# A change to a kernel

A Trainium2 kernel in raw Bass. Each change is traced through the code before it is run; then its result is given, and at the end why.

## The inputs

From the reference program:

~~~python
kernel_name = 'mk_adaln_ffn_d2_seqx_r8_590d56'
~~~

The reference program's inputs, by name, type and shape:

~~~text
x: float32 [16, 128, 256]
cond_2048: float32 [16, 256]
L0_cond_Wq: float32 [128, 128]
L0_cond_Wo: float32 [128, 128]
L0_ffn_lut: float32 [16]
L0_ffn_gate_idx: int32 [688, 256]
L0_ffn_up_idx: int32 [688, 256]
L0_ffn_down_idx: int32 [256, 688]
L1_cond_W_emb: float32 [256, 512]
L1_cond_b_emb: float32 [512]
L1_cond_g_norm: float32 [256]
L1_cond_W_qkv: float32 [256, 768]
L1_cond_g_q: float32 [16]
L1_cond_g_k: float32 [16]
L1_cond_W_out: float32 [256, 256]
L1_ffn_Wr: float32 [256, 4]
L1_ffn_br: float32 [4]
L1_ffn_Wg: float32 [4, 256, 1024]
L1_ffn_Wu: float32 [4, 256, 1024]
L1_ffn_Wd: float32 [4, 1024, 256]
~~~

## The kernel

This version passes the check below. Parts that the changes do not touch are left out, as marked.

~~~python
from contextlib import ExitStack
import numpy as np
import concourse.bass as bass
from concourse import mybir
F32 = mybir.dt.float32
BF16 = mybir.dt.bfloat16
I32 = mybir.dt.int32
ALU = mybir.AluOpType
ACT = mybir.ActivationFunctionType
AX = mybir.AxisListType
P = 128
B, D, T = 16, 128, 256
KT = T // P
H0, DK0 = 8, 16
PAIRS = H0 // 2
SCALE0 = DK0 ** -0.5
INTER = 688
MT = -(-INTER // P)
MLAST = INTER - (MT - 1) * P
LUT = 16
H1, DK1 = 16, 16
EPS = 1e-6
E, FF = 4, 1024
FT = FF // P
TOK = B * D
CH = 512
TPC = CH // P
SLOTS = TOK // P + E - 1
ROW = 2 * T + 2
NEG = 1e30
DUMMY = 2 * TOK
GCOLS = KT * INTER
WCOLS = 2 * GCOLS + MT * T
LCH = B
LW = WCOLS // LCH
C_ID, C_TRI, C_SQ, C_SK, C_EV, C_ROWS = 0, P, 2 * P, 2 * P + 1, 2 * P + 2, 2 * P + 3
HS = 32
GROUP = P // HS
RSQRT = 0x5f3759df
NEWTON = 3
C_N = C_ROWS + SLOTS
def constants():
    c = np.zeros((P, C_N), np.float32)
    p = np.arange(P)
    c[:, C_ID:C_ID + P] = np.eye(P)
    c[:, C_TRI:C_TRI + P] = p[:, None] < p[None, :]
    slot, r = p % 64 // 16, p % 64
    c[:, C_SQ] = np.where((slot == 2) | (r == 50), -1, 0)
    c[:, C_SK] = np.where(slot == 1, -1, np.where((r == 48) | (r == 49), 1, 0))
    c[:, C_EV] = (r == 48) | (r == 49)
    c[:, C_ROWS:] = np.arange(SLOTS)
    return c
def program(nc, x, cond, condT, consts, wqT, woT, lut, idx_all, w_emb, b_emb, g_norm, w_qkv, g_q, g_k,
            w_out, w_outT, w_r, b_r, w_g, w_u, w_d, out, routed):
    with ExitStack() as ctx:
        def sb(name, shape, dt=F32):
            return ctx.enter_context(nc.sbuf_tensor(name, shape, dt))
        def sem(name):
            return ctx.enter_context(nc.semaphore(name))
        PA, PB, PC, PD = (ctx.enter_context(nc.psum_tensor(n, [P, 1024], F32)) for n in ("PA", "PB", "PC", "PD"))
        cst = sb("cst", [P, C_N])
        ident = cst[:, C_ID:C_ID + P]
        identb = sb("identb", [P, P], BF16)
        ones = sb("ones", [P, P])
        ck = sb("ck", [P, KT, B])
        rows = sb("rows", [P, B, ROW])
        HALF = E * KT * FF
        arena = sb("arena", [P, 3 * HALF])
        at = [0]
        def f32(*shape):
            n = int(np.prod(shape))
            v = arena[:, at[0]:at[0] + n]
            at[0] += n
            return v
        def bf(*shape):
            n = int(np.prod(shape)) // 2
            v = arena[:, at[0]:at[0] + n].bitcast(BF16)
            at[0] += n
            return v
        def hi_lo(k):
            v = arena[:, k * HALF:(k + 1) * HALF].bitcast(BF16)
            return v[:, 0:HALF], v[:, HALF:2 * HALF]
        (wg_hi, wg_lo), (wu_hi, wu_lo), (wd_hi, wd_lo) = hi_lo(0), hi_lo(1), hi_lo(2)
        xall = f32(B, T).rearrange("p (b t) -> p b t", b=B)
        mk = f32(B, T).rearrange("p (b t) -> p b t", b=B)
        c_hi = bf(KT, TOK).rearrange("p (k t) -> p k t", k=KT)
        c_lo = bf(KT, TOK).rearrange("p (k t) -> p k t", k=KT)
        w0_hi, w0_lo = bf(WCOLS), bf(WCOLS)
        at_lookup = at[0]
        idx = f32(LW).bitcast(I32)
        bit = f32(2, 4, LW).bitcast(I32).rearrange("p (a n c) -> p a n c", a=2, n=4)
        pick = f32(2, LUT // 2, LW).rearrange("p (a n c) -> p a n c", a=2, n=LUT // 2)
        at[0] = at_lookup
        h_hi = bf(MT, CH).rearrange("p (m t) -> p m t", m=MT)
        h_lo = bf(MT, CH).rearrange("p (m t) -> p m t", m=MT)
        assert max(at[0], at_lookup + (9 + LUT) * LW) <= 3 * HALF
        def w0(w, which, kt, m):
            o = which * GCOLS + kt * INTER + m * P
            return w[:, o:o + P]
        def w0d(w, m):
            n = P if m < MT - 1 else MLAST
            o = 2 * GCOLS + m * T
            return w[0:n, o:o + T]
        SMALL = 5248
# ... lines 105 to 127 left out
        A = part([P, PAIRS * T], BF16)
# ... lines 129 to 136 left out
        wst = sb("wst", [P, 3, FF])
# ... lines 138 to 178 left out
        wz = sb("wz", [P, 1])
# ... lines 180 to 203 left out
        S = {}
        def new(*names):
            for n in names:
                S[n] = sem("s_" + n)
        new("x", "mk", "x_rest", "mk_rest", "cst", "ck", "wq", "lut", "small3", "wqkv", "idx", "pad", "scat", "ones", "init", "wq3", "kprep",
            "lutd", "bit", "entry", "pick", "w0h", "w0l",
            "xm", "xs0", "xs1", "absent", "pq", "a", "q32", "qk", "kh", "kk", "sa", "max", "mc", "mt", "q2", "st", "ex", "v", "vu", "ctx", "cq", "rd", "cn", "ct",
            "wo", "c", "ch", "cl",
            "g", "sil", "u", "hf", "hh", "hl", "dn", "x1",
            "w2a", "w2r", "w2", "emb", "gcol", "gg", "gb", "gmx",
            "ssq", "rstd", "nwx", "xr", "xt3", "xnT", "qkv", "sq", "raw", "mean", "ms", "nw", "qkn", "qg", "h4", "l4",
            "qT", "qTe", "kTe", "s3", "e3", "v1", "c3", "cq1", "rd3", "on", "oT", "t3", "te3", "lg",
            "wst0", "wst1", "wst2", "wsh0", "wsh1", "wsh2", "wsl0", "wsl1", "wsl2",
            "rv", "r", "rx", "rp", "tok", "te", "slot", "rows",
            "xld0", "xld1", "res0", "res1", "tT", "th", "tl", "gu", "gs", "uu", "hm", "hT", "hTh", "hTl", "y", "yo", "so0", "so1", "idn")
        def unless_first(engine, semaphore, count):
            if not (isinstance(count, int) and count <= 0):
                engine.wait_ge(semaphore, count)
        block = ctx.enter_context(nc.Block())
        LAST = B - 1
        U = B // 2
        @block.sync
        def _(sp):
            first, rest = slice(0, 2), slice(2, B)
            masks = cond.rearrange("(o b) t -> o b t", o=1).broadcast_to([P, B, T])
            sp.dma_start(xall[:, first], x[first].rearrange("b d t -> d b t")).then_inc(S["x"], 16)
            sp.dma_start(mk[:, first], masks[:, first]).then_inc(S["mk"], 16)
            sp.dma_start(wq1[:], wqT).then_inc(S["wq"], 16)
            sp.dma_start(cst[:], consts).then_inc(S["cst"], 16)
            sp.dma_start(wo1[:], woT).then_inc(S["wq"], 16)
            sp.dma_start(xall[:, rest], x[rest].rearrange("b d t -> d b t")).then_inc(S["x_rest"], 16)
            sp.dma_start(mk[:, rest], masks[:, rest]).then_inc(S["mk_rest"], 16)
            def load_x(b, par):
                sp.dma_start(xs[:, par, :], x[bass.ds(b, 1)].rearrange("b d t -> d (b t)")).then_inc(S[f"xs{par}"], 16)
            def load_index(i):
                sp.wait_ge(S["bit"], 4 * i)
                sp.dma_start(idx, idx_all[:, bass.ds(i * LW, LW)]).then_inc(S["idx"], 16)
            def load_next(i, par):
                load_index(i + 1)
                sp.wait_ge(S["v"], i)
                load_x(i + 1, 1 - par)
            sp.dma_start(idx, idx_all[:, 0:LW]).then_inc(S["idx"], 16)
            load_x(0, 0)
            load_x(1, 1)
            load_index(1)
            with sp.Fori(1, U) as u:
                load_next(2 * u - 1, 1)
                load_next(2 * u, 0)
            sp.wait_ge(S["x1"], B)
            sp.wait_ge(S["pad"], 16 * SLOTS)
            def weight_pieces(u):
                for n, w in enumerate((w_g, w_u, w_d)):
                    unless_first(sp, S[f"wsl{n}"], u)
                    sp.dma_start(wst[:, n, :], w[:, bass.ds(u * FF, FF)]).then_inc(S[f"wst{n}"], 16)
            weight_pieces(0)
            with sp.Fori(1, U) as u:
                weight_pieces(u)
            sp.wait_ge(S["scat"], 16 * B)
            def load_input(j):
                if j >= 2:
                    sp.wait_ge(S["tT"], j - 1)
                sp.dma_start(xin[:, j % 2, :], routed[j * P:(j + 1) * P, 0:T]).then_inc(S[f"xld{j % 2}"], 16)
            load_input(0)
            for j in range(SLOTS):
                if j + 1 < SLOTS:
                    load_input(j + 1)
                if j >= 2:
                    sp.wait_ge(S["yo"], j - 1)
                    sp.wait_ge(S["idn"], j - 1)
                sp.dma_start(xres[:, j % 2, :], routed[j * P:(j + 1) * P, T:ROW]).then_inc(S[f"res{j % 2}"], 16)
        @block.gpsimd
        def _(pool):
            nc.gpsimd.memset(ones[:], 1.0).then_inc(S["ones"], 1)
            nc.gpsimd.memset(wz[:], 0.0).then_inc(S["ones"], 1)
            nc.gpsimd.memset(pad, 0.0).then_inc(S["ones"], 1)
            nc.gpsimd.iota(rows[:, :, ROW - 1:ROW].bitcast(I32), pattern=[[P, B], [0, 1]], base=0,
                           channel_multiplier=1).then_inc(S["tok"], 1)
            pool.wait_ge(S["ones"], 3)
            nc.gpsimd.memset(pad[:, ROW - 1:ROW].bitcast(I32), DUMMY).then_inc(S["ones"], 1)
            def table_parts(c, par):
                pool.wait_ge(S["pick"], 3 * c + 3)
                o = bass.ds(c * LW, LW)
                nc.gpsimd.tensor_tensor(w0_hi[:, o], pick[:, par, 0, :], wz[:].broadcast_to([P, LW]), ALU.add).then_inc(S["w0h"], 1)
                pool.wait_ge(S["w0h"], c + 1)
                nc.gpsimd.tensor_tensor(w0_lo[:, o], pick[:, par, 0, :], w0_hi[:, o], ALU.subtract).then_inc(S["w0l"], 1)
            def context_parts(b):
                pool.wait_ge(S["c"], b + 1)
                o = bass.ds(b * P, P)
                c32 = c_out.rearrange("p (k t) -> p k t", k=KT)
                nc.gpsimd.tensor_tensor(c_hi[:, :, o], c32, wz[:].unsqueeze(2).broadcast_to([P, KT, P]), ALU.add
                                        ).then_inc(S["ch"], 1)
                pool.wait_ge(S["ch"], b + 1)
                nc.gpsimd.tensor_tensor(c_lo[:, :, o], c32, c_hi[:, :, o], ALU.subtract).then_inc(S["cl"], 1)
            def projected(b, par):
                nc.gpsimd.tensor_tensor(xm[:, par, :].unsqueeze(1), xall[:, bass.ds(b, 1), :], mk[:, bass.ds(b, 1), :],
                                        ALU.mult).then_inc(S["xm"], 1)
                nc.gpsimd.tensor_tensor(absent[0:1, par, :].unsqueeze(1), ones[0:1, 0:1].unsqueeze(1).broadcast_to([1, 1, T]),
                                        mk[0:1, bass.ds(b, 1), :], ALU.subtract).then_inc(S["xm"], 1)
            def keys(b, par, n):
                if n == 0 and not (isinstance(b, int) and b < 2):
                    pool.wait_ge(S["st"], 8 * (b - 1))
                o = slice(n * 512, (n + 1) * 512)
                pool.wait_ge(S["a"], 2 * b + n + 1)
                nc.gpsimd.tensor_tensor(ks[:, par, o], A[:, o], cst[:, C_SK:C_SK + 1].broadcast_to([P, 512]), ALU.mult
                                        ).then_inc(S["kh"], 1)
                pool.wait_ge(S["q32"], 2 * b + n + 1)
                pool.wait_ge(S["kh"], 2 * b + n + 1)
                nc.gpsimd.tensor_tensor(ks[:, par, o], ks[:, par, o], q32[:, o], ALU.add).then_inc(S["kk"], 1)
            def body(i, par, before=True, after=2):
                if after >= 2:
                    pool.wait_ge(S["pq"], 2 * i + 2)
                    projected(i + 2, par)
                if after >= 1:
                    keys(i + 1, 1 - par, 0)
                if before:
                    context_parts(i - 2)
                table_parts(i - 1, 1 - par)
                if after >= 1:
                    keys(i + 1, 1 - par, 1)
            pool.wait_ge(S["x"], 16)
            pool.wait_ge(S["mk"], 16)
            projected(0, 0)
            nc.gpsimd.memset(vu[:], 1.0).then_inc(S["ones"], 1)
            projected(1, 1)
            pool.wait_ge(S["cst"], 16)
# ... lines 329 to 337 left out
            with pool.Fori(1, U - 2) as u:
                body(2 * u + 1, 1)
                body(2 * u + 2, 0)
            body(LAST - 2, 1)
            body(LAST - 1, 0, after=1)
            body(LAST, 1, after=0)
            context_parts(LAST - 1)
            table_parts(LAST, 1)
            context_parts(LAST)
            pool.wait_ge(S["ones"], 5)
            for j in range(SLOTS):
                pool.dma_start(routed[j * P:(j + 1) * P, :], pad).then_inc(S["pad"], 16)
            def split(n, dst_hi, dst_lo, u):
                pool.wait_ge(S[f"wst{n}"], 16 * (u + 1))
                o = bass.ds(u * FF, FF)
                nc.gpsimd.tensor_tensor(dst_hi[:, o], wst[:, n, :], wz[:].broadcast_to([P, FF]), ALU.add).then_inc(S[f"wsh{n}"], 1)
                pool.wait_ge(S[f"wsh{n}"], u + 1)
                nc.gpsimd.tensor_tensor(dst_lo[:, o], wst[:, n, :], dst_hi[:, o], ALU.subtract).then_inc(S[f"wsl{n}"], 1)
            pool.wait_ge(S["x1"], B)
            with pool.Fori(0, U) as u:
                split(0, wg_hi, wg_lo, u)
                split(1, wu_hi, wu_lo, u)
                split(2, wd_hi, wd_lo, u)
            pool.wait_ge(S["pad"], 16 * SLOTS)
            pool.wait_ge(S["slot"], 1)
            pool.wait_ge(S["rows"], 1)
            pool.wait_ge(S["tok"], 1)
            for j in range(B):
                pool.indirect_dma_start(routed, bass.IndirectOffsetOnAxis(ap=slot[:, j:j + 1], axis=0),
                                        rows[:, j, :], None).then_inc(S["scat"], 16)
            for j in range(SLOTS):
                pool.wait_ge(S["yo"], j + 1)
                pool.wait_ge(S["idn"], j + 1)
                pool.indirect_dma_start(out, bass.IndirectOffsetOnAxis(ap=tokn[:, j % 2:j % 2 + 1], axis=0),
                                        yo[:, j % 2, :], None, bounds_check=TOK - 1,
                                        oob_is_err=False).then_inc(S[f"so{j % 2}"], 16)
            for j in range(2):
                pool.wait_ge(S[f"so{j}"], 16 * ((SLOTS - j + 1) // 2))
        @block.scalar
        def _(act):
            act.dma_start(ck[:], condT).then_inc(S["ck"], 16)
            act.dma_start(lutb[:], lut.broadcast_to([P, LUT])).then_inc(S["lut"], 16)
            for dst, src in ((wemb[:], w_emb.rearrange("(k p) n -> p k n", p=P)), (bemb[:], b_emb), (gnorm[:], g_norm),
                             (gqk[:, 0, :], g_q.broadcast_to([P, DK1])), (gqk[:, 1, :], g_k.broadcast_to([P, DK1])),
# ... lines 382 to 386 left out
            def fixed():
                act.wait_ge(S["cst"], 16)
            fixed()
            def round_q(b, n):
                o = slice(n * 512, (n + 1) * 512)
                act.wait_ge(S["pq"], 2 * b + n + 1)
                unless_first(act, S["qk"], 2 * b)
                unless_first(act, S["kk"], 2 * b)
                nc.scalar.activation(A[:, o], PA[:, o], ACT.Identity, bias=cst[:, C_EV:C_EV + 1]).then_inc(S["a"], 1)
                nc.scalar.copy(q32[:, o], PA[:, o]).then_inc(S["q32"], 1)
            def values(b, par):
                act.wait_ge(S["v"], b + 1)
                if not (isinstance(b, int) and b < 2):
                    act.wait_ge(S["ctx"], b - 1)
                nc.scalar.copy(vu[:, par, :, :, 0:DK0], PD[:, 0:T].rearrange("p (k h d) -> p k h d", k=KT, h=H0)
                               ).then_inc(S["vu"], 1)
            def exps(b, c):
                unless_first(act, S["ctx"], b)
                for s in range(2):
                    act.wait_ge(S["st"], 8 * b + 2 * c + s + 1)
                    o = slice(s * 512, (s + 1) * 512)
                    nc.scalar.activation(probs[:, c, o], PC[:, o], ACT.Exp, scale=SCALE0).then_inc(S["ex"], 1)
            def context_out(b):
                act.wait_ge(S["wo"], b + 1)
                unless_first(act, S["cl"], b)
                nc.scalar.copy(c_out, PD[:, 512:512 + T]).then_inc(S["c"], 1)
            def entries(c, par, part):
                act.wait_ge(S["bit"], 4 * c + 4)
                if not (isinstance(c, int) and c < 2):
                    act.wait_ge(S["w0l"], c - 1)
                for j in range(2 * part, 2 * part + 2):
                    nc.scalar.activation(pick[:, par, j, :], bit[:, par, 0, :], ACT.Identity, scale=lutd[:, j:j + 1],
                                         bias=lutb[:, 2 * j:2 * j + 1]).then_inc(S["entry"], 1)
# ... lines 420 to 425 left out
            for part_ in range(4):
                entries(0, 0, part_)
            def body(i, par, before=True, after=True):
                exps(i - 1, 0)
                values(i - 1, 1 - par)
# ... lines 431 to 456 left out
            def sum_squares(b):
                act.wait_ge(S["x1"], b + 1)
                unless_first(act, S["ssq"], b)
                fixed()
                nc.scalar.activation(sqx[:].unsqueeze(1), rows[:, bass.ds(b, 1), T:2 * T], ACT.Square,
                                     scale=T ** -0.5, accum_out=ssq[:, bass.ds(b, 1)]).then_inc(S["ssq"], 1)
            def gate_chunk(c, before=True):
                for m in range(MT):
                    if m == MT // 2 and before:
# ... lines 466 to 483 left out
            def scaled(b):
                unless_first(act, S["xt3"], b)
                fixed()
                nc.scalar.activation(xr.unsqueeze(1), rows[:, bass.ds(b, 1), T:2 * T], ACT.Copy, scale=rstd[:, bass.ds(b, 1)]
                                     ).then_inc(S["xr"], 1)
            def modulated(b):
                act.wait_ge(S["xt3"], b + 1)
                unless_first(act, S["qkv"], 2 * b)
                fixed()
                for kt in range(KT):
                    nc.scalar.activation(xnT[:, kt, :], PB[:, 512 + kt * P:512 + (kt + 1) * P], ACT.Identity,
                                         scale=gcol[:, kt, bass.ds(b, 1)], bias=scol[:, kt, bass.ds(b, 1)]).then_inc(S["xnT"], 1)
            def squares(b):
                act.wait_ge(S["qkv"], 2 * b + 1)
                unless_first(act, S["mean"], b)
                nc.scalar.activation(sq, PB[:, 0:512], ACT.Square, scale=DK1 ** -0.5).then_inc(S["sq"], 1)
                unless_first(act, S["qkn"], 2 * b)
                nc.scalar.copy(qk_raw.rearrange("p a h d -> p (a h d)"), PB[:, 0:512]).then_inc(S["raw"], 1)
            def values1(b, par):
                act.wait_ge(S["qkv"], 2 * b + 2)
                if not (isinstance(b, int) and b < 2):
                    act.wait_ge(S["c3"], b - 1)
                nc.scalar.copy(v1[:, par, :, 0:DK1], PB[:, 512:512 + T].rearrange("p (h d) -> p h d", h=H1)
                               ).then_inc(S["v1"], 1)
            def high_parts(b):
                act.wait_ge(S["qg"], b + 1)
                unless_first(act, S["qT"], 2 * b)
                unless_first(act, S["l4"], 2 * b)
                nc.scalar.copy(q4[:, :, 0:2, :], qk[:, 0].unsqueeze(2).broadcast_to([P, H1, 2, DK1])).then_inc(S["h4"], 1)
                act.wait_ge(S["qkn"], 2 * b + 2)
                nc.scalar.copy(k4[:, :, 0::2, :], qk[:, 1].unsqueeze(2).broadcast_to([P, H1, 2, DK1])).then_inc(S["h4"], 1)
            def exps1(b, par, c):
                act.wait_ge(S["s3"], 2 * b + c + 1)
                if not (isinstance(b, int) and b < 2):
                    act.wait_ge(S["c3"], b - 1)
                nc.scalar.activation(probs[:, 2 * par + c, :], PA[:], ACT.Exp, scale=DK1 ** -0.5, bias=gb[:]
                                     ).then_inc(S["e3"], 1)
            def qT_out(b):
                act.wait_ge(S["qT"], 2 * b + 1)
                unless_first(act, S["s3"], 2 * b)
                nc.scalar.copy(qT, PC[:, 0:512].bitcast(BF16)).then_inc(S["qTe"], 1)
            def result(b):
                act.wait_ge(S["t3"], b + 1)
                fixed()
                nc.scalar.copy(rows[:, bass.ds(b, 1), 0:T], PD[:, 512:512 + T].unsqueeze(1)).then_inc(S["te3"], 1)
# ... lines 529 to 531 left out
            def body1(i, par, before=True, after=2):
                if before:
                    result(i - 2)
                if after:
                    squares(i + 1)
                qT_out(i)
                if after >= 2:
                    scaled(i + 2)
                exps1(i, par, 0)
                if after:
                    values1(i + 1, 1 - par)
                if after >= 2:
                    modulated(i + 2)
                exps1(i, par, 1)
                if after:
                    high_parts(i + 1)
# ... lines 548 to 565 left out
            def x_high(j, par):
                act.wait_ge(S["tT"], j + 1)
                nc.scalar.copy(xT_hi[:, par, :], PD[:, 0:T]).then_inc(S["th"], 1)
            def gate(j):
                act.wait_ge(S["gu"], j + 1)
                unless_first(act, S["hm"], j)
                nc.scalar.activation(gs, PA[:], ACT.Silu).then_inc(S["gs"], 1)
            def h_high(j):
                act.wait_ge(S["hT"], j + 1)
                unless_first(act, S["y"], j)
                nc.scalar.copy(hT_hi, PC[:]).then_inc(S["hTh"], 1)
            def tile(j, par, more=True):
                h_high(j - 1)
                gate(j)
                if more:
                    x_high(j + 1, 1 - par)
# ... lines 582 to 593 left out
        def _(pe):
# ... lines 595 to 601 left out
            def project(b, par, pr):
                if pr == 0:
                    pe.wait_ge(S["xm"], 2 * b + 2)
                    unless_first(pe, S["q32"], 2 * b)
                mm(PA[:, pr * T:(pr + 1) * T], wq3[:, pr].rearrange("p a b c -> p (a b c)"), xm[:, par, :], start=True, stop=False)
                ins = mm(PA[:, pr * T:(pr + 1) * T], absent_row[:], absent[0:1, par, :], start=False, stop=True)
                if pr % 2:
                    ins.then_inc(S["pq"], 1)
            def project_v(b, par, half):
                pe.wait_ge(S[f"xs{par}"], 16 * (half + 1))
                unless_first(pe, S["cq"], b)
                for kt in range(KT):
                    ins = mm(PD[:, kt * P:(kt + 1) * P], xs[:, par, kt * P:(kt + 1) * P], wq1[:], start=True, stop=True)
                ins.then_inc(S["v"], 1)
            def scores(b, par, c, s):
                pe.wait_ge(S["qk"], 2 * b + 1 + c // 2)
                pe.wait_ge(S["kk"], 2 * b + 1 + c // 2)
                unless_first(pe, S["max"], 8 * b + 2 * c + s - 1)
                r = slice(64 * s, 64 * s + 64)
                for qt in range(KT):
                    ins = mm(PB[:, s * 512 + qt * T:s * 512 + (qt + 1) * T],
                             qs[r, par, c * T + qt * P:c * T + (qt + 1) * P], ks[r, par, c * T:(c + 1) * T],
                             start=True, stop=True)
                ins.then_inc(S["sa"], 1)
# ... lines 626 to 636 left out
            def contexts(b, par):
                pe.wait_ge(S["vu"], b + 1)
                pe.wait_ge(S["ex"], 8 * b + 8)
                for s in range(2):
                    for kt in range(KT):
                        for pr in range(PAIRS):
                            o = s * 512 + (pr % 2) * T
                            ins = mm(PD[pr * HS:(pr + 1) * HS, s * T:(s + 1) * T], vu[:, par, kt, 2 * pr + s, :],
                                     probs[:, (pr // 2) * KT + kt, o:o + T], start=(kt == 0), stop=(kt == KT - 1))
                ins.then_inc(S["ctx"], 1)
            def max_rows(b):
                pe.wait_ge(S["mc"], 3 * b + 3)
                if not (isinstance(b, int) and b < 2):
                    pe.wait_ge(S["c"], b - 1)
                M = PD[:, 512:1024].bitcast(BF16)
                for pr in range(PAIRS):
                    for qt in range(KT):
                        ins = pe.transpose(M[:, pr * T + qt * P:pr * T + (qt + 1) * P], mcol[:, qt, pr, :], identb[:])
                ins.then_inc(S["mt"], 1)
            def outputs0(b):
                pe.wait_ge(S["ct"], b + 1)
                pe.wait_ge(S["q2"], min(b + 2, B) if isinstance(b, int) else b + 2)
                if isinstance(b, int) and b == LAST:
                    pe.wait_ge(S["c"], LAST)
                for qt in range(KT):
                    ins = mm(PD[:, 512 + qt * P:512 + (qt + 1) * P], cT[:, qt * P:(qt + 1) * P], wo1[:], start=True, stop=True)
                ins.then_inc(S["wo"], 1)
# ... lines 664 to 718 left out
                def up(m):
                    for which, bank, done in ((0, PA, "g"), (1, PB, "u")):
                        unless_first(pe, S["hf"], MT * c + max(m - 1, 0))
                        o = bank[:, (m % 2) * 512:(m % 2 + 1) * 512]
                        k = 0
                        for kt in range(KT):
                            for w, v in ((w0_hi, c_hi), (w0_hi, c_lo), (w0_lo, c_hi)):
                                ins = mm(o, w0(w, which, kt, m), v[:, kt, tok], start=(k == 0), stop=(k == 3 * KT - 1))
                                k += 1
                        ins.then_inc(S[done], 1)
# ... lines 729 to 758 left out
            def turn_x(b):
                pe.wait_ge(S["xr"], b + 1)
                unless_first(pe, S["v1"], b)
                for kt in range(KT):
                    ins = pe.transpose(PB[:, 512 + kt * P:512 + (kt + 1) * P], xr[:, kt * P:(kt + 1) * P], ident)
                ins.then_inc(S["xt3"], 1)
            def queries_keys(b):
                pe.wait_ge(S["xnT"], 2 * b + 2)
                unless_first(pe, S["raw"], b)
                for kt in range(KT):
                    ins = mm(PB[:, 0:512], xnT[:, kt, :], wqkv[:, kt, 0:512], start=(kt == 0), stop=(kt == KT - 1))
                ins.then_inc(S["qkv"], 1)
            def values1(b):
                pe.wait_ge(S["xnT"], 2 * b + 2)
                for kt in range(KT):
                    ins = mm(PB[:, 512:512 + T], xnT[:, kt, :], wqkv[:, kt, 512:768], start=(kt == 0), stop=(kt == KT - 1))
                ins.then_inc(S["qkv"], 1)
            def turn(b):
                for n, (src, done) in enumerate(((q4, "qTe"), (k4, "kTe"))):
                    pe.wait_ge(S["l4"], 2 * b + n + 1)
                    unless_first(pe, S[done], b)
                    bank = PC[:, n * 512:(n + 1) * 512].bitcast(BF16)
                    for pr in range(H1 // 2):
                        ins = pe.transpose(bank[:, pr * P:(pr + 1) * P],
                                           src[:, 2 * pr:2 * pr + 2].rearrange("p h s d -> p (h s d)"), identb[:])
                    ins.then_inc(S["qT"], 1)
# ... lines 785 to 806 left out
            def outputs(b):
                pe.wait_ge(S["oT"], b + 1)
                unless_first(pe, S["lg"], b)
                unless_first(pe, S["te3"], b)
                for kt in range(KT):
                    ins = mm(PD[:, 512:512 + T + E], oT[:, kt, :], w2[:, kt, :], start=(kt == 0), stop=(kt == KT - 1))
                ins.then_inc(S["t3"], 1)
            def body1(i, par, before=True, after=2):
                if after >= 1:
                    queries_keys(i + 1)
                turn(i)
                if before:
                    contexts1(i - 1, 1 - par)
                scores1(i, 0)
                if after >= 1:
                    values1(i + 1)
                if after >= 2:
                    turn_x(i + 2)
                scores1(i, 1)
                if before:
                    outputs(i - 1)
# ... lines 828 to 833 left out
            with pe.Fori(1, U - 1) as u:
                body1(2 * u, 0)
                body1(2 * u + 1, 1)
            body1(LAST - 1, 0, after=1)
            body1(LAST, 1, after=0)
            contexts1(LAST, 1)
            outputs(LAST)
            pe.wait_ge(S["r"], 1)
            flat = oh[:].rearrange("p b e -> p (b e)")
            mm(PA[:, 0:B * E], cst[:, C_TRI:C_TRI + P], flat, start=True, stop=True)
            mm(PB[:, 0:B * E], ones[:], flat, start=True, stop=True).then_inc(S["rp"], 1)
            for n in range(3):
                pe.wait_ge(S[f"wsl{n}"], U)
            pe.wait_ge(S["te"], 1)
            def tile_in(j, half, par):
                pe.wait_ge(S[f"xld{par}"], 16 * (half + 1))
                unless_first(pe, S["tl"], j)
                for kt in range(KT):
                    ins = pe.transpose(PD[:, kt * P:(kt + 1) * P], xin[:, par, kt * P:(kt + 1) * P], ident)
                ins.then_inc(S["tT"], 1)
            def gate_up(j, par, e, bank, w_hi, w_lo, free, done):
                pe.wait_ge(S["tl"], j + 1)
                unless_first(pe, S[free], j)
                for n in range(2):
                    k = 0
# ... lines 859 to 865 left out
            def turn_h(j):
                pe.wait_ge(S["hm"], j + 1)
                unless_first(pe, S["hTl"], j)
                for f in range(FT):
                    ins = pe.transpose(PC[:, f * P:(f + 1) * P], hh[:, f * P:(f + 1) * P], ident)
                ins.then_inc(S["hT"], 1)
# ... lines 872 to 882 left out
            def expert_of(j):
                return pe.value_load(te[0:1, bass.ds(j, 1)], min_val=0, max_val=E - 1)
            def tile(j, half, par, more=True):
                gate_up(j, par, expert_of(j), PA, wg_hi, wg_lo, "gs", "gu")
                turn_h(j - 1)
                gate_up(j, par, expert_of(j), PB, wu_hi, wu_lo, "hm", "uu")
                if more:
                    tile_in(j + 1, half + par, 1 - par)
                down(j - 1, expert_of(j - 1))
# ... lines 892 to 905 left out
        def _(dve):
# ... lines 907 to 921 left out
            pairs = lutb[:].rearrange("p (j t) -> p j t", t=2)
            v.tensor_tensor(lutd[:], pairs[:, :, 1], pairs[:, :, 0], ALU.subtract).then_inc(S["lutd"], 1)
            dve.wait_ge(S["kprep"], 1)
            def bits(c, par):
                dve.wait_ge(S["idx"], 16 * c + 16)
                if not (isinstance(c, int) and c < 2):
                    dve.wait_ge(S["pick"], 3 * (c - 1))
                    dve.wait_ge(S["entry"], 8 * (c - 1))
                for n in range(4):
                    v.tensor_scalar(bit[:, par, n, :], idx, 1 << n, None, ALU.bitwise_and).then_inc(S["bit"], 1)
            def select(par, n):
                step = 1 << n
                k = (LUT // 2) // step
                tree = pick[:, par].rearrange("p (k s) c -> p k s c", k=k)
                v.copy_predicated(tree[:, :, 0, :], bit[:, par, n, :].unsqueeze(1).broadcast_to([P, k, LW]),
                                  tree[:, :, step // 2, :]).then_inc(S["pick"], 1)
            def stack(b, par):
                if not (isinstance(b, int) and b < 2):
                    dve.wait_ge(S["st"], 8 * (b - 1))
                for n in range(2):
                    dve.wait_ge(S["q32"], 2 * b + n + 1)
                    o = slice(n * 512, (n + 1) * 512)
                    v.scalar_tensor_tensor(out=qs[:, par, o], in0=A[:, o], scalar=cst[:, C_SQ:C_SQ + 1], in1=q32[:, o],
                                           op0=ALU.mult, op1=ALU.add).then_inc(S["qk"], 1)
            def maxima(b, piece=None, par=0, before=False):
                for c in range(4):
                    for s in range(2):
# ... lines 949 to 956 left out
                        v.tensor_reduce(nmax[:, c, s, :], PB[:, s * 512:(s + 1) * 512].rearrange("p (a k) -> p a k", k=T),
                                        AX.X, ALU.max, negate=True).then_inc(S["max"], 1)
                        if before and 2 * c + s < 3:
                            normalise(b - 2, 2 * c + s + 1)
# ... lines 961 to 966 left out
                dve.wait_ge(S["mc"], 3 * b + 1)
                v.tensor_tensor(cols[:, :, :, :, 49], nmax[:], cols[:, :, :, :, 48], ALU.subtract).then_inc(S["mc"], 1)
                v.tensor_copy(mcol[:, :, :, 50::64].rearrange("p q r s -> p q (r s)"),
                              nbig[:, :, bass.ds(b, 1)].broadcast_to([P, KT, 2 * PAIRS])).then_inc(S["mc"], 1)
            def add_max(b, par):
                dve.wait_ge(S["mt"], b + 1)
                v.tensor_tensor(qs[:, par, :], PD[:, 512:1024].bitcast(BF16), qs[:, par, :], ALU.add).then_inc(S["q2"], 1)
# ... lines 974 to 990 left out
            def body(i, par, before=True, after=True):
                if before:
                    normalise(i - 2, 0)
                maxima(i, i - 1, 1 - par, before)
                if after:
                    bits(i + 1, 1 - par)
                    stack(i + 1, 1 - par)
                add_max(i, par)
# ... lines 999 to 1026 left out
            dve.wait_ge(S["gg"], 1)
            v.tensor_reduce(gb[:], gg[:], AX.X, ALU.max, apply_absolute_value=True).then_inc(S["gmx"], 1)
            dve.wait_ge(S["gmx"], 1)
            v.tensor_scalar(gb[:], gb[:], -(DK1 ** 0.5), None, ALU.mult).then_inc(S["gb"], 1)
            dve.wait_ge(S["emb"], 1)
            for kt in range(KT):
                v.tensor_scalar(gcol[:, kt, :], PC[:, kt * B:(kt + 1) * B], bemb[:, kt:kt + 1], 1.0, ALU.add, ALU.add
                                ).then_inc(S["gcol"], 1)
                v.tensor_scalar(scol[:, kt, :], PC[:, (KT + kt) * B:(KT + kt + 1) * B], bemb[:, KT + kt:KT + kt + 1], None,
                                ALU.add).then_inc(S["gcol"], 1)
            dve.wait_ge(S["gcol"], 4)
            for kt in range(KT):
# ... lines 1039 to 1042 left out
            def hidden_chunk(c):
                for m in range(MT):
# ... lines 1045 to 1053 left out
                    dve.wait_ge(S["hh"], k + 1)
                    v.tensor_tensor(h_lo[0:n, m, :], hf[0:n, m % 2, :], h_hi[0:n, m, :], ALU.subtract).then_inc(S["hl"], 1)
                dve.wait_ge(S["dn"], MT * c + MT)
                for t in range(TPC):
                    b = TPC * c + t
                    v.tensor_tensor(rows[:, bass.ds(b, 1), T:2 * T],
                                    (PC, PD)[t // 2][:, (t % 2) * 512:(t % 2) * 512 + T].unsqueeze(1),
                                    xall[:, bass.ds(b, 1), :], ALU.add).then_inc(S["x1"], 1)
            hidden_chunk(0)
            with dve.Fori(1, TOK // CH) as c:
                hidden_chunk(c)
            def guess(y, x):
                return v.tensor_scalar(y.bitcast(I32), x.bitcast(I32), 1, None, ALU.arith_shift_right)
            def guess_end(y):
                return v.tensor_scalar(y.bitcast(I32), y.bitcast(I32), -1.0, float(RSQRT), ALU.mult, ALU.add)
            def square(t, y):
                return v.scalar_tensor_tensor(out=t, in0=y, scalar=-0.5, in1=y, op0=ALU.mult, op1=ALU.mult)
            def times(t, x):
                return v.tensor_tensor(t, t, x, ALU.mult)
            def better(y, t):
                return v.scalar_tensor_tensor(out=y, in0=t, scalar=1.5, in1=y, op0=ALU.add, op1=ALU.mult)
            dve.wait_ge(S["ssq"], B)
            v.tensor_scalar(ssq[:], ssq[:], EPS, None, ALU.add).then_inc(S["nwx"], 1)
            dve.wait_ge(S["nwx"], 1)
            guess(rstd[:], ssq[:]).then_inc(S["rstd"], 1)
# ... lines 1079 to 1088 left out
            def kT_out(b):
                dve.wait_ge(S["qT"], 2 * b + 2)
                unless_first(dve, S["s3"], 2 * b)
                v.tensor_copy(kT, PC[:, 512:1024].bitcast(BF16)).then_inc(S["kTe"], 1)
            STEPS = 2 + 3 * NEWTON
            def mean_squares(b):
                dve.wait_ge(S["sq"], b + 1)
                v.tensor_reduce(ms[:], sq.rearrange("p (h d) -> p h d", d=DK1), AX.X, ALU.add).then_inc(S["mean"], 1)
                dve.wait_ge(S["mean"], b + 1)
                v.tensor_scalar(ms[:], ms[:], EPS, None, ALU.add).then_inc(S["ms"], 1)
            def factors(b, k):
                if k == 0:
                    dve.wait_ge(S["ms"], b + 1)
                else:
                    dve.wait_ge(S["nw"], STEPS * b + k)
                if k == 0:
                    step = guess(rs[:], ms[:])
                elif k == 1:
                    step = guess_end(rs[:])
                elif k % 3 == 2:
                    step = square(newt[:], rs[:])
                elif k % 3 == 0:
                    step = times(newt[:], ms[:])
                else:
                    step = better(rs[:], newt[:])
                step.then_inc(S["nw"], 1)
            def scaled_qk(b):
                dve.wait_ge(S["raw"], b + 1)
                dve.wait_ge(S["nw"], STEPS * b + STEPS)
                unless_first(dve, S["h4"], 2 * b)
                unless_first(dve, S["l4"], 2 * b)
                for n in range(2):
                    v.tensor_tensor(qk[:, n], qk_raw[:, n],
                                    rs[:, n * H1:(n + 1) * H1].unsqueeze(2).broadcast_to([P, H1, DK1]), ALU.mult
                                    ).then_inc(S["qkn"], 1)
                dve.wait_ge(S["qkn"], 2 * b + 1)
                v.tensor_tensor(qk[:, 0], qk[:, 0], gg[:].unsqueeze(1).broadcast_to([P, H1, DK1]), ALU.mult
                                ).then_inc(S["qg"], 1)
            def low_parts(b):
                dve.wait_ge(S["h4"], 2 * b + 1)
                v.tensor_tensor(q4[:, :, 2:4, :], qk[:, 0].unsqueeze(2).broadcast_to([P, H1, 2, DK1]), q4[:, :, 0:2, :],
                                ALU.subtract).then_inc(S["l4"], 1)
                dve.wait_ge(S["h4"], 2 * b + 2)
                v.tensor_tensor(k4[:, :, 1::2, :], qk[:, 1].unsqueeze(2).broadcast_to([P, H1, 2, DK1]), k4[:, :, 0::2, :],
                                ALU.subtract).then_inc(S["l4"], 1)
            def contexts_by_token(b):
                dve.wait_ge(S["c3"], b + 1)
                v.transpose(cq1, PD[:, 0:H1 * HS]).then_inc(S["cq1"], 1)
            def denominators(b):
                dve.wait_ge(S["cq1"], b + 1)
                v.reciprocal(rden1[:], cq1.rearrange("p (n d) -> p n d", d=HS)[:, :, DK1]).then_inc(S["rd3"], 1)
            def quotients(b):
                dve.wait_ge(S["rd3"], b + 1)
                v.tensor_tensor(cn1.rearrange("p (n s d) -> p s n d", s=2, d=DK1),
                                cq1.rearrange("p (s n d) -> p s n d", s=2, d=HS)[:, :, :, 0:DK1],
                                rden1[:].rearrange("p (s n) -> p s n", s=2).unsqueeze(3).broadcast_to([P, 2, H1 // 2, DK1]),
                                ALU.mult).then_inc(S["on"], 1)
            def quotients_by_column(b):
                dve.wait_ge(S["on"], b + 1)
                unless_first(dve, S["t3"], b)
                v.transpose(oT.rearrange("p k t -> p (k t)"), cn1).then_inc(S["oT"], 1)
            def logits(b):
                dve.wait_ge(S["te3"], b + 1)
                v.tensor_tensor(lg[:, bass.ds(b, 1), :], PD[:, 512 + T:512 + T + E].unsqueeze(1), br[:].unsqueeze(1), ALU.add
                                ).then_inc(S["lg"], 1)
            def body1(i, results=True, before=True, after=True):
                if after:
                    mean_squares(i + 1)
                kT_out(i)
                if after:
                    factors(i + 1, 0)
                if results:
                    logits(i - 2)
                if after:
                    factors(i + 1, 1)
                if before:
                    contexts_by_token(i - 1)
                if after:
                    factors(i + 1, 2)
                if before:
                    denominators(i - 1)
                if after:
                    factors(i + 1, 3)
                if after:
                    factors(i + 1, 4)
                if before:
                    quotients(i - 1)
                if after:
                    factors(i + 1, 5)
                    factors(i + 1, 6)
                if before:
                    quotients_by_column(i - 1)
                if after:
                    factors(i + 1, 7)
                    factors(i + 1, 8)
                    factors(i + 1, 9)
                    factors(i + 1, 10)
                    scaled_qk(i + 1)
                    low_parts(i + 1)
            mean_squares(0)
            for k in range(STEPS):
                factors(0, k)
            scaled_qk(0)
            low_parts(0)
            body1(0, results=False, before=False)
            body1(1, results=False)
            with dve.Fori(1, U - 1) as u:
                body1(2 * u)
                body1(2 * u + 1)
            body1(LAST - 1)
            body1(LAST, after=False)
            logits(LAST - 1)
            contexts_by_token(LAST)
            denominators(LAST)
            quotients(LAST)
            quotients_by_column(LAST)
            logits(LAST)
            n_r = [0]
            def done(ins):
                ins.then_inc(S["rv"], 1)
                n_r[0] += 1
                dve.wait_ge(S["rv"], n_r[0])
            dve.wait_ge(S["lg"], B)
            wide = lmx[:].unsqueeze(2).broadcast_to([P, B, E])
            done(v.tensor_reduce(lmx[:], lg[:], AX.X, ALU.max))
            v.tensor_tensor(ex[:], lg[:], wide, ALU.subtract).then_inc(S["rx"], 1)
            done(v.tensor_tensor(oh[:], lg[:], wide, ALU.is_equal))
            done(v.tensor_copy(taken[:], oh[:, :, 0]))
# ... lines 1217 to 1248 left out
            def x_low(j, par):
                dve.wait_ge(S["th"], j + 1)
                v.tensor_tensor(xT_lo[:, par, :], PD[:, 0:T], xT_hi[:, par, :], ALU.subtract).then_inc(S["tl"], 1)
            def hidden(j):
                dve.wait_ge(S["gs"], j + 1)
                dve.wait_ge(S["uu"], j + 1)
                unless_first(dve, S["hT"], j)
                v.tensor_tensor(hh, PB[:], gs, ALU.mult).then_inc(S["hm"], 1)
            def h_low(j):
                dve.wait_ge(S["hTh"], j + 1)
                unless_first(dve, S["y"], j)
                v.tensor_tensor(hT_lo, PC[:], hT_hi, ALU.subtract).then_inc(S["hTl"], 1)
            def result(j, par, half, back):
                dve.wait_ge(S["y"], j + 1)
                dve.wait_ge(S[f"res{par}"], 16 * half + 16)
                if back:
                    dve.wait_ge(S[f"so{par}"], 16 * half)
                v.tensor_copy(tokn[:, par:par + 1], xres[:, par, T + 1:T + 2].bitcast(I32)).then_inc(S["idn"], 1)
                v.scalar_tensor_tensor(out=yo[:, par, :], in0=PD[:, 512:512 + T], scalar=xres[:, par, T:T + 1],
                                       in1=xres[:, par, 0:T], op0=ALU.mult, op1=ALU.add).then_inc(S["yo"], 1)
            x_low(0, 0)
            hidden(0)
            x_low(1, 1)
            def tile(j, par, half, back, more=True):
                h_low(j - 1)
                hidden(j)
                if more:
                    x_low(j + 1, 1 - par)
                result(j - 1, 1 - par, half, back)
# ... lines 1278 to 1286 left out
def kernel(x, cond_2048, L0_cond_Wq, L0_cond_Wo, L0_ffn_lut, L0_ffn_gate_idx, L0_ffn_up_idx, L0_ffn_down_idx,
# ... lines 1288 to 1290 left out
    from concourse.bass_utils import run_bass_kernel_spmd
    def by_rows(w):
        w = np.asarray(w)
        return w.reshape(-1, P, w.shape[-1]).transpose(1, 0, 2).reshape(P, -1)
    down = np.asarray(L0_ffn_down_idx).T
    down = np.concatenate([down, np.zeros((MT * P - INTER, T), down.dtype)])
    arrays = {
        "x": x, "cond": cond_2048, "condT": np.asarray(cond_2048).T.reshape(KT, P, B).transpose(1, 0, 2),
        "consts": constants(), "wqT": np.asarray(L0_cond_Wq).T, "woT": np.asarray(L0_cond_Wo).T,
        "lut": np.asarray(L0_ffn_lut).reshape(1, LUT),
        "idx_all": np.concatenate([by_rows(np.asarray(L0_ffn_gate_idx).T), by_rows(np.asarray(L0_ffn_up_idx).T),
                                   by_rows(down)], axis=1),
        "w_emb": L1_cond_W_emb, "b_emb": np.asarray(L1_cond_b_emb).reshape(4, P).T,
        "g_norm": np.asarray(L1_cond_g_norm).reshape(KT, P).T, "w_qkv": L1_cond_W_qkv,
        "g_q": np.asarray(L1_cond_g_q).reshape(1, DK1), "g_k": np.asarray(L1_cond_g_k).reshape(1, DK1),
        "w_out": L1_cond_W_out, "w_outT": np.asarray(L1_cond_W_out).T, "w_r": L1_ffn_Wr,
        "b_r": np.asarray(L1_ffn_br).reshape(1, E),
        "w_g": by_rows(np.asarray(L1_ffn_Wg).reshape(E * T, FF)), "w_u": by_rows(np.asarray(L1_ffn_Wu).reshape(E * T, FF)),
        "w_d": by_rows(np.asarray(L1_ffn_Wd).reshape(E * FF, T)),
    }
    arrays = {f"in_{k}": np.ascontiguousarray(a) for k, a in arrays.items()}
    nc = bacc.Bacc("TRN2", target_bir_lowering=False, num_devices=1)
    args = [nc.dram_tensor(k, a.shape, mybir.dt.from_np(a.dtype), kind="ExternalInput").ap() for k, a in arrays.items()]
    out = nc.dram_tensor("out", (TOK, T), F32, kind="ExternalOutput").ap()
    routed = nc.dram_tensor("routed", (SLOTS * P, ROW), F32, kind="Internal").ap()
    program(nc, *args, out, routed)
    got = run_bass_kernel_spmd(nc, [arrays], core_ids=[0]).results[0]["out"]
    return got.reshape(B, D, T)
~~~

## The check

Each version is built for the chip and then run in the instruction-level simulator with its race detector on. The run must end, and the outputs must be finite and agree with the reference within bounds. A version can fail by a data race, a semaphore race, a deadlock, NaN or inf, wrong values, a read of memory that it has not written, or a refusal by the build. The simulator fills memory that was never written with NaN and refuses most reads of bytes that still belong to an earlier tile.

## Change 1, to the kernel above

~~~diff
--- before.py
+++ after.py
@@ -51,7 +51,7 @@
     c[:, C_ROWS:] = np.arange(SLOTS)
     return c
 def program(nc, x, cond, condT, consts, wqT, woT, lut, idx_all, w_emb, b_emb, g_norm, w_qkv, g_q, g_k,
-            w_out, w_outT, w_r, b_r, w_g, w_u, w_d, out, routed):
+            w_out, w_outT, w_r, b_r, w_all, out, routed):
     with ExitStack() as ctx:
         def sb(name, shape, dt=F32):
             return ctx.enter_context(nc.sbuf_tensor(name, shape, dt))
@@ -77,10 +77,12 @@
             v = arena[:, at[0]:at[0] + n].bitcast(BF16)
             at[0] += n
             return v
-        def hi_lo(k):
-            v = arena[:, k * HALF:(k + 1) * HALF].bitcast(BF16)
-            return v[:, 0:HALF], v[:, HALF:2 * HALF]
-        (wg_hi, wg_lo), (wu_hi, wu_lo), (wd_hi, wd_lo) = hi_lo(0), hi_lo(1), hi_lo(2)
+        w_parts = arena[:].bitcast(BF16)
+        all_hi, all_lo = w_parts[:, 0:3 * HALF], w_parts[:, 3 * HALF:6 * HALF]
+        (wg_hi, wu_hi, wd_hi), (wg_lo, wu_lo, wd_lo) = ([v[:, k * HALF:(k + 1) * HALF] for k in range(3)]
+                                                        for v in (all_hi, all_lo))
+        PIECE = 3 * HALF // B
+        SUB = PIECE // 3
         xall = f32(B, T).rearrange("p (b t) -> p b t", b=B)
         mk = f32(B, T).rearrange("p (b t) -> p b t", b=B)
         c_hi = bf(KT, TOK).rearrange("p (k t) -> p k t", k=KT)
@@ -213,7 +215,7 @@
             "w2a", "w2r", "w2", "emb", "gcol", "gg", "gb", "gmx",
             "ssq", "rstd", "nwx", "xr", "xt3", "xnT", "qkv", "sq", "raw", "mean", "ms", "nw", "qkn", "qg", "h4", "l4",
             "qT", "qTe", "kTe", "s3", "e3", "v1", "c3", "cq1", "rd3", "on", "oT", "t3", "te3", "lg",
-            "wst0", "wst1", "wst2", "wsh0", "wsh1", "wsh2", "wsl0", "wsl1", "wsl2",
+            "wst0", "wst1", "wst2", "wsh", "wsl0", "wsl1", "wsl2",
             "rv", "r", "rx", "rp", "tok", "te", "slot", "rows",
             "xld0", "xld1", "res0", "res1", "tT", "th", "tl", "gu", "gs", "uu", "hm", "hT", "hTh", "hTl", "y", "yo", "so0", "so1", "idn")
         def unless_first(engine, semaphore, count):
@@ -251,13 +253,17 @@
                 load_next(2 * u, 0)
             sp.wait_ge(S["x1"], B)
             sp.wait_ge(S["pad"], 16 * SLOTS)
-            def weight_pieces(u):
-                for n, w in enumerate((w_g, w_u, w_d)):
-                    unless_first(sp, S[f"wsl{n}"], u)
-                    sp.dma_start(wst[:, n, :], w[:, bass.ds(u * FF, FF)]).then_inc(S[f"wst{n}"], 16)
-            weight_pieces(0)
+            def weight_pieces(u, par):
+                for n in range(3):
+                    if not (isinstance(u, int) and u < 2):
+                        sp.wait_ge(S[f"wsl{n}"], u - 1)
+                    sp.dma_start(wst[:, n, par * SUB:(par + 1) * SUB], w_all[:, bass.ds(u * PIECE + n * SUB, SUB)]
+                                 ).then_inc(S[f"wst{n}"], 16)
+            weight_pieces(0, 0)
+            weight_pieces(1, 1)
             with sp.Fori(1, U) as u:
-                weight_pieces(u)
+                weight_pieces(2 * u, 0)
+                weight_pieces(2 * u + 1, 1)
             sp.wait_ge(S["scat"], 16 * B)
             def load_input(j):
                 if j >= 2:
@@ -347,17 +353,9 @@
             pool.wait_ge(S["ones"], 5)
             for j in range(SLOTS):
                 pool.dma_start(routed[j * P:(j + 1) * P, :], pad).then_inc(S["pad"], 16)
-            def split(n, dst_hi, dst_lo, u):
-                pool.wait_ge(S[f"wst{n}"], 16 * (u + 1))
-                o = bass.ds(u * FF, FF)
-                nc.gpsimd.tensor_tensor(dst_hi[:, o], wst[:, n, :], wz[:].broadcast_to([P, FF]), ALU.add).then_inc(S[f"wsh{n}"], 1)
-                pool.wait_ge(S[f"wsh{n}"], u + 1)
-                nc.gpsimd.tensor_tensor(dst_lo[:, o], wst[:, n, :], dst_hi[:, o], ALU.subtract).then_inc(S[f"wsl{n}"], 1)
             pool.wait_ge(S["x1"], B)
-            with pool.Fori(0, U) as u:
-                split(0, wg_hi, wg_lo, u)
-                split(1, wu_hi, wu_lo, u)
-                split(2, wd_hi, wd_lo, u)
+            for u in range(B):
+                pool.dma_start(all_hi[:, u * PIECE:(u + 1) * PIECE], w_all[:, u * PIECE:(u + 1) * PIECE]).then_inc(S["wsh"], 16)
             pool.wait_ge(S["pad"], 16 * SLOTS)
             pool.wait_ge(S["slot"], 1)
             pool.wait_ge(S["rows"], 1)
@@ -843,7 +841,7 @@
             mm(PA[:, 0:B * E], cst[:, C_TRI:C_TRI + P], flat, start=True, stop=True)
             mm(PB[:, 0:B * E], ones[:], flat, start=True, stop=True).then_inc(S["rp"], 1)
             for n in range(3):
-                pe.wait_ge(S[f"wsl{n}"], U)
+                pe.wait_ge(S[f"wsl{n}"], B)
             pe.wait_ge(S["te"], 1)
             def tile_in(j, half, par):
                 pe.wait_ge(S[f"xld{par}"], 16 * (half + 1))
@@ -1151,10 +1149,17 @@
                 dve.wait_ge(S["te3"], b + 1)
                 v.tensor_tensor(lg[:, bass.ds(b, 1), :], PD[:, 512 + T:512 + T + E].unsqueeze(1), br[:].unsqueeze(1), ALU.add
                                 ).then_inc(S["lg"], 1)
-            def body1(i, results=True, before=True, after=True):
+            def weight_low(u, n, par):
+                dve.wait_ge(S["wsh"], 16 * u + 16)
+                dve.wait_ge(S[f"wst{n}"], 16 * u + 16)
+                o = bass.ds(u * PIECE + n * SUB, SUB)
+                v.tensor_tensor(all_lo[:, o], wst[:, n, par * SUB:(par + 1) * SUB], all_hi[:, o], ALU.subtract
+                                ).then_inc(S[f"wsl{n}"], 1)
+            def body1(i, par, results=True, before=True, after=True):
                 if after:
                     mean_squares(i + 1)
                 kT_out(i)
+                weight_low(i, 0, par)
                 if after:
                     factors(i + 1, 0)
                 if results:
@@ -1184,19 +1189,22 @@
                     factors(i + 1, 9)
                     factors(i + 1, 10)
                     scaled_qk(i + 1)
+                weight_low(i, 1, par)
+                if after:
                     low_parts(i + 1)
+                weight_low(i, 2, par)
             mean_squares(0)
             for k in range(STEPS):
                 factors(0, k)
             scaled_qk(0)
             low_parts(0)
-            body1(0, results=False, before=False)
-            body1(1, results=False)
+            body1(0, 0, results=False, before=False)
+            body1(1, 1, results=False)
             with dve.Fori(1, U - 1) as u:
-                body1(2 * u)
-                body1(2 * u + 1)
-            body1(LAST - 1)
-            body1(LAST, after=False)
+                body1(2 * u, 0)
+                body1(2 * u + 1, 1)
+            body1(LAST - 1, 0)
+            body1(LAST, 1, after=False)
             logits(LAST - 1)
             contexts_by_token(LAST)
             denominators(LAST)
@@ -1305,8 +1313,9 @@
         "g_q": np.asarray(L1_cond_g_q).reshape(1, DK1), "g_k": np.asarray(L1_cond_g_k).reshape(1, DK1),
         "w_out": L1_cond_W_out, "w_outT": np.asarray(L1_cond_W_out).T, "w_r": L1_ffn_Wr,
         "b_r": np.asarray(L1_ffn_br).reshape(1, E),
-        "w_g": by_rows(np.asarray(L1_ffn_Wg).reshape(E * T, FF)), "w_u": by_rows(np.asarray(L1_ffn_Wu).reshape(E * T, FF)),
-        "w_d": by_rows(np.asarray(L1_ffn_Wd).reshape(E * FF, T)),
+        "w_all": np.concatenate([by_rows(np.asarray(L1_ffn_Wg).reshape(E * T, FF)),
+                                 by_rows(np.asarray(L1_ffn_Wu).reshape(E * T, FF)),
+                                 by_rows(np.asarray(L1_ffn_Wd).reshape(E * FF, T))], axis=1),
     }
     arrays = {f"in_{k}": np.ascontiguousarray(a) for k, a in arrays.items()}
     nc = bacc.Bacc("TRN2", target_bir_lowering=False, num_devices=1)
~~~

### Trace

**Step 1. The hunks in order.**
- `program`: `w_g, w_u, w_d` become one DRAM input, `w_all`.
- Arena: `all_hi` is the first 3·HALF bf16 and `all_lo` the second. The six weight names become slices of them, and `PIECE` and `SUB` are new.
- Semaphores: `wsh0..2` become one `wsh`.
- SP: `weight_pieces(u, par)` fills half-slots of `wst`, incrementing `wst{n}` and waiting on `wsl{n}`.
- Pool: `split` and its loop go. Sixteen DMAs from `w_all` to `all_hi` increment `wsh`.
- PE: the final wait on `wsl{n}` goes from U to B.
- DVE: `weight_low` writes `all_lo` in three places of `body1`, which gains `par`.
- Host: `w_all` is the concatenation of the three weights.

**Step 2. Sizes and indices.** HALF = 4·2·1024 = 8192, so 3·HALF = 24576. PIECE = 24576/16 = 1536 and SUB = 512. Each of the three weights has 8192 columns after `by_rows` (8 blocks of 1024, or 32 blocks of 256), so `w_all` is [128, 24576]. `wst` is [P, 3, 1024], and par·512..par·512+512 fits. The last trip has u = 15, n = 2: offset 23040 + 1024 = 24064, plus 512 gives 24576, exactly the end. `arena[:]` as bf16 has 49152 elements, split at 24576. Column k·HALF of `all_hi` holds weight k, in the order gate, up, down of the host's concatenation. The indices agree.

**Step 3. Legality of the new operands.** The Pool DMA reads F32 and writes BF16. The Trainium skill's DMA page ties a cast to SWDGE, and this DMA is issued by `pool`, so it is allowed. `weight_low` reads `wst` (F32) and `all_hi` (BF16) in SBUF and writes `all_lo`. Both inputs start at partition 0, so the two-input quadrant hazard does not arise.

**Step 4. Does new data overwrite live arena bytes?** In f32 columns, `xall` is 0..4096, `mk` 4096..8192, `c_hi` and `c_lo` 8192..12288, `w0_hi` and `w0_lo` 12288..16576 and `h_hi`/`h_lo` 16576..19648. `all_hi` covers 0..12288 and `all_lo` 12288..24576. The Pool DMAs come after `pool.wait_ge(S["x1"], B)`. The last `x1` follows `dve.wait_ge(S["dn"], MT * c + MT)` and is itself the last printed read of `xall`. DVE writes `all_lo` in `body1`, after `hidden_chunk`, with the down matmuls counted by `dn`. The printed lines order all of these.

**Step 5. Can the new waits form a cycle?** SP needs `x1` = 16 and `pad` = 16·19 = 304. Pool issues the pad DMAs before it waits for `x1`, and DVE produces `x1` before any `weight_low`. `weight_pieces(2, 0)` waits for `wsl0` ≥ 1, supplied by `weight_low(0, 0, 0)`, whose own waits are on `wst0` and `wsh`. A middle trip, u = 8, waits for `wsl{n}` ≥ 7, which piece 6 supplies. The last, u = 15, waits for 14, supplied by piece 13. PE's `wsl{n}` ≥ 16 follows `weight_low(15, ...)`, and that trip is run with `after=False` yet still calls all three pieces. There is no cycle.

**Step 6. Is each half-slot of `wst` free when refilled?** Piece u uses half u % 2, last read by piece u−2, whose completion makes `wsl{n}` = u−1. `sp.wait_ge(S[f"wsl{n}"], u - 1)` covers it, so write-after-read holds.

**Step 7. What does `wst0` ≥ 16 prove?** SP runs `weight_pieces(0, 0)` and `weight_pieces(1, 1)` with no wait between them. So `wst0` has two DMAs in flight, each adding 16 as up to 16 engine completions. DVE's first wait is `dve.wait_ge(S[f"wst{n}"], 16 * u + 16)`, that is 16 at u = 0. The Trainium skill's DMA page says that completion is not FIFO per issuing engine, and that two in-flight DMAs sharing a semaphore let increments of the later one meet the earlier one's wait. For example, 15 engines done with piece 0 plus one engine done with piece 1 gives 16 with one share of piece 0 missing. The removed version had one in flight, held by `unless_first(sp, S[f"wsl{n}"], u)`. The relaxed `u - 1` keeps two in flight from the start and in the steady state: piece 9 is allowed once `wsl{n}` ≥ 8, while piece 8 need not have landed. The neighbouring code uses `xs0`/`xs1` and `xld0`/`xld1` for two slots, while this one has no par in its semaphore name. The wait is ambiguous.

**Step 8. What does `wsh` ≥ 16·u + 16 prove?** Pool issues sixteen DMAs back to back, all with `.then_inc(S["wsh"], 16)` and no wait between. DVE waits for 16 at u = 0, 144 at u = 8 and 256 at u = 15. Only 256 is the full sum. At u = 0, sixteen increments may come from pieces 0, 1 and 2 together, and `weight_low(0, 0, 0)` may read columns 0..512 of `all_hi` before every partition has landed. This is the same fault with a deeper queue. The `pad` and `scat` streams escape it, because their waits are for the totals, `16 * SLOTS` and `16 * B`.

**Step 9. PE's reads of the high parts.** PE waits only on `wsl{n}` ≥ 16. The DVE queue is in order, and `weight_low(15, ...)` waited for `wsh` ≥ 256, the full total, so `all_hi` is complete for PE. That chain is sound; only the intermediate waits of steps 7 and 8 are not.

**Step 10. Left-out lines.** The bodies of `gate_up` and `down` are partly unseen, but they take the weight slices under the same names and widths. Nothing in the verdict depends on them.

**Step 11. Weighing.** Shapes, dtypes, aliasing and progress hold. The fault is in the two counted waits: `wst{n}`, met by increments of two DMAs, and `wsh`, met by increments of up to sixteen. It is structural, there on every trip but the last. The stale read of `all_hi` or `wst` would be its consequence, so the ambiguous wait should be reported ahead of a data race. The forecast is a semaphore race, most likely at DVE's first `weight_low`. The residual doubt is whether the detector takes DMAs of one queue to be ordered.

Verdict before the run: it fails with a semaphore race (chance of passing: 12 in 100).

### Result

The version failed with a semaphore race.

~~~text
SemaphoreRace: DVE (I-6132) waits for semaphore $200 s_wsh >= 16, which can be met by Pool (I-585) (incremented it to 16) and also by Pool (I-600) (incremented it to 256): on hardware the wait may pass after either.
~~~

## Trying a fix

Step 8 found it: DVE's I-6132 is the `weight_low` wait for `s_wsh` >= 16, and Pool's I-585 (to 16) and I-600 (to 256) are the first and sixteenth cast DMAs. Step 7's `wst{n}` has the same slip; both streams need one DMA in flight per semaphore.

~~~diff
--- before.py
+++ after.py
@@ -216,5 +216,5 @@
             "ssq", "rstd", "nwx", "xr", "xt3", "xnT", "qkv", "sq", "raw", "mean", "ms", "nw", "qkn", "qg", "h4", "l4",
             "qT", "qTe", "kTe", "s3", "e3", "v1", "c3", "cq1", "rd3", "on", "oT", "t3", "te3", "lg",
-            "wst0", "wst1", "wst2", "wsh", "wsl0", "wsl1", "wsl2",
+            "wst00", "wst01", "wst10", "wst11", "wst20", "wst21", "wsh0", "wsh1", "wsl0", "wsl1", "wsl2",
             "rv", "r", "rx", "rp", "tok", "te", "slot", "rows",
             "xld0", "xld1", "res0", "res1", "tT", "th", "tl", "gu", "gs", "uu", "hm", "hT", "hTh", "hTl", "y", "yo", "so0", "so1", "idn")
@@ -259,5 +259,5 @@
                         sp.wait_ge(S[f"wsl{n}"], u - 1)
                     sp.dma_start(wst[:, n, par * SUB:(par + 1) * SUB], w_all[:, bass.ds(u * PIECE + n * SUB, SUB)]
-                                 ).then_inc(S[f"wst{n}"], 16)
+                                 ).then_inc(S[f"wst{n}{par}"], 16)
             weight_pieces(0, 0)
             weight_pieces(1, 1)
@@ -356,5 +356,7 @@
             pool.wait_ge(S["x1"], B)
             for u in range(B):
-                pool.dma_start(all_hi[:, u * PIECE:(u + 1) * PIECE], w_all[:, u * PIECE:(u + 1) * PIECE]).then_inc(S["wsh"], 16)
+                if u >= 2:
+                    pool.wait_ge(S["wsl2"], u - 1)
+                pool.dma_start(all_hi[:, u * PIECE:(u + 1) * PIECE], w_all[:, u * PIECE:(u + 1) * PIECE]).then_inc(S[f"wsh{u % 2}"], 16)
             pool.wait_ge(S["pad"], 16 * SLOTS)
             pool.wait_ge(S["slot"], 1)
@@ -1151,6 +1153,6 @@
                                 ).then_inc(S["lg"], 1)
             def weight_low(u, n, par):
-                dve.wait_ge(S["wsh"], 16 * u + 16)
-                dve.wait_ge(S[f"wst{n}"], 16 * u + 16)
+                dve.wait_ge(S[f"wsh{par}"], 8 * (u - par) + 16)
+                dve.wait_ge(S[f"wst{n}{par}"], 8 * (u - par) + 16)
                 o = bass.ds(u * PIECE + n * SUB, SUB)
                 v.tensor_tensor(all_lo[:, o], wst[:, n, par * SUB:(par + 1) * SUB], all_hi[:, o], ALU.subtract
~~~

Piece u-2 has passed all its waits before piece u adds to the same semaphore: `wsl{n}` holds SP and the new `wsl2` wait holds Pool. Counts run 16 to 128 per parity, and DVE waits on both parities' last pieces before PE proceeds. Pool's wait cannot close a cycle, since pieces 0 and 1 need none. Four more semaphores and a data race hidden behind the first fault are the remaining risks, both small. Chance of passing: 86 in 100.

The patched version passed the check.

The run confirms that the patch as a whole cures the reported race; it was not run on a chip. The `wst{n}{par}` hunk was not run alone, so that second race rests on the reading in step 7 and not on a run. The cause's "both streams need one DMA in flight per semaphore" is too strong for `wsh`: a wait for the full 256 on every trip would also be sound. Given up: Pool issues at most two casting DMAs ahead of DVE.

## Why change 1 failed

The rule comes from the Trainium skill's DMA page: a DMA's engines finish independently, so a later DMA's increments on a shared semaphore can fill an earlier one's count. Before the change, `wsh{n}` counted Pool's own `tensor_tensor` instructions, not DMAs, and `unless_first(sp, S[f"wsl{n}"], u)` kept one DMA per `wst{n}` in flight.

A chip could meet the fault too: the page reports stale partitions on trn2 from this pattern, and here DVE could subtract an `all_hi` that has not landed.

The trace in hindsight. The forecast was right. Step 8 decided it, and step 11 placed the failure at DVE's first `weight_low`, which the wait for 16 in the message bears out.

Steps 2, 5 and 7 hold on recount where they carry the verdict: PIECE is 1536, the last slice ends at 24576, 19 slots give 304, and `wsl{n}` ≥ 8 does admit piece 9 while piece 8 may be in flight.

The result settles the doubt in step 11 for Pool's DMAs on `wsh`: the detector does not take their increments as ordered for this wait. Step 7's `wst{n}` fault is neither confirmed nor denied by a run, and the patched version does not have it. Step 4's "The printed lines order all of these" goes too far: DVE's wait on `dn` is printed, but the lines that increment `dn` are left out. Its list also omits `idx`, `bit` and `pick`, in columns 16576..23276, which `all_lo` covers too. Step 10 calls `gate_up` and `down` partly unseen, but the body of `down` is not printed at all, so its slices cannot be read from the page. The verdict rested on neither point.

To carry over. When a change puts more than one DMA in flight on a semaphore, check each wait below the full total: another DMA's increments can meet it unless they are ordered after the wait or after the increments that the wait counts. Either wait for the full total, or hold back the next DMA on that semaphore until one of these orders holds; a semaphore for each slot lets the slots be in flight together.
